# A change to a kernel

A Trainium2 kernel in Tile for eight cores. Each change is traced through the code before it is run; then its result is given, and at the end why.

## The inputs

From the reference program:

~~~python
kernel_name = 'mk_seq_preln_d1_jaxref_r4_4f69de'
~~~

The reference program's inputs, by name, type and shape, before any split over the cores:

~~~text
L0_attn_x: bfloat16 [16, 1024, 256]
L0_attn_Wq: bfloat16 [256, 256]
L0_attn_Wk: bfloat16 [256, 256]
L0_attn_Wv: bfloat16 [256, 256]
L0_attn_Wo: bfloat16 [256, 256]
L0_ffn_ln_g: bfloat16 [256]
L0_ffn_ln_b: bfloat16 [256]
L0_ffn_Wr: bfloat16 [256, 7]
L0_ffn_W1: bfloat16 [7, 256, 1024]
L0_ffn_W3: bfloat16 [7, 256, 1024]
L0_ffn_W2: bfloat16 [7, 1024, 256]
L0_ffn_W1s: bfloat16 [256, 1024]
L0_ffn_W3s: bfloat16 [256, 1024]
L0_ffn_W2s: bfloat16 [1024, 256]
~~~

## The kernel

This version passes the check below. Parts that the changes do not touch are left out, as marked.

~~~python
import numpy as np
import concourse.bass as bass
from concourse import mybir
from concourse.replica_groups import PhysicalAddress, get_dma_mask_from_physical
from concourse.libnrt import logical_to_physical_core_id
BF = mybir.dt.bfloat16
F16 = mybir.dt.float16
F32 = mybir.dt.float32
I32 = mybir.dt.int32
U32 = mybir.dt.uint32
ALU = mybir.AluOpType
ACTF = mybir.ActivationFunctionType
AX = mybir.AxisListType
NC = 8
D = 256
DFF = 1024
NE = 7
CAP = 732
EPS = 1e-5
NBLK = 17
NWIN = 16
Q0 = [0] + [64 + 63 * k for k in range(14)] + [929, 960]
WIN = list(range(16)) + [15]
GW = [0, 2, 4, 6, 8, 10, 12, 14, 15]
EORDER = (0, 4, 1, 2, 5, 3, 6)
GROUPS = [list(range(NC))]
def input_shard_spec():
    return {"L0_attn_x": (("core_a", "core_b", "hbm"), None, None)}
def _kstart(i):
    return 0 if i == 0 else (897 if i >= 15 else Q0[i] - 32)
def _pos(key):
    return key + key // 127
# ... lines 33 to 75 left out
def _rank_tables():
    w = np.zeros((NC, 64, 128), np.float32)
    for r in range(NC):
        for rr in range(NC):
            for jj in range(8):
                for j in range(8):
                    w[r, rr * 8 + jj, j * 16:j * 16 + 16] = float(jj < j or (jj == j and rr < r)) - 1.0
    return w
def kernel(tc, ins, outs):
# ... lines 85 to 100 left out
        R, b = g // 2, g % 2
# ... lines 102 to 110 left out
    z_d = nc.dram_tensor("z_rows", [2048, D], F16)
    k_d = [nc.dram_tensor(f"k_rows{b}", [2, 256, 1032], F16) for b in range(2)]
    q_d = [nc.dram_tensor(f"q_rows{b}", [2, 256, 1024], F16) for b in range(2)]
    r_d = nc.dram_tensor("r_rows", [2048 + 128, D], F16)
    c_d = [nc.dram_tensor(f"c_rows{b}", [16, 1024], F16) for b in range(2)]
    from contextlib import ExitStack
    with ExitStack() as es:
        cpool = es.enter_context(tc.tile_pool(name="const", bufs=1))
        wpool = es.enter_context(tc.tile_pool(name="wts", bufs=1))
        epool = es.enter_context(tc.tile_pool(name="ewts", bufs=2))
        pp = es.enter_context(tc.tile_pool(name="persist", bufs=1))
        sp = es.enter_context(tc.tile_pool(name="work", bufs=3))
        ps = es.enter_context(tc.tile_pool(name="psum", bufs=2, space=bass.MemoryType.PSUM))
        def ps_sc():
            return ps.tile([128, 2, 512], F32, tag="sc", name="ps_sc", bufs=2)
        def ps_mm():
            return ps.tile([128, 512], F32, tag="mm", name="ps_mm", bufs=3)
        def ps_o():
            return ps.tile([128, 512], F32, tag="mm", name="ps_o", bufs=3)
        def ps_tr(shape, dt=F16):
            return ps.tile(shape, dt, tag="tr", name="ps_tr", bufs=1)
        xs = []
        for b in range(2):
            xt = pp.tile([128, 8, D], BF, name=f"x{b}")
            nc.sync.dma_start(out=xt[:], in_=x_in[b, :, :].rearrange("(t p) d -> p t d", p=128))
            xs.append(xt)
        ct = cpool.tile([128, cols], BF, name="ct")
        nc.sync.dma_start(out=ct[:], in_=const_d[:, :])
        def C(k, n):
            return ct[:, offs[k]:offs[k] + n]
        ident = C("ident", 128)
        masks = C("masks", NBLK * 64).rearrange("p (m q) -> p m q", m=NBLK)
# ... lines 143 to 149 left out
        wqkvo = epool.tile([128, 4, 2, D], BF, tag="w1e", name="wqkvo")
        for n, nm in enumerate(("L0_attn_Wq", "L0_attn_Wk", "L0_attn_Wv", "L0_attn_Wo")):
            nc.sync.dma_start(out=wqkvo[:, n, :, :], in_=ins[nm][:, :].rearrange("(c p) h -> p c h", p=128))
        rk = cpool.tile([64, 128], F16, name="rk")
        nc.sync.dma_start(out=rk[:], in_=rank_d[bass.ds(pid * 64, 64), :])
        vt = cpool.tile([128, 161], F32, name="vt")
        nc.sync.dma_start(out=vt[:], in_=val_d[:, :])
        cd = cpool.tile([128, 16, 8], I32, name="cd")
        nc.sync.dma_start(out=cd[:], in_=code_d[:, :].rearrange("p (g e) -> p g e", g=16))
        gb = cpool.tile([128, 2, 2], BF, name="gb")
        gbf = cpool.tile([128, 2, 2], F32, name="gbf")
        nc.sync.dma_start(out=gb[:, 0, :], in_=ins["L0_ffn_ln_g"][:].rearrange("(c p) -> p c", p=128))
        nc.sync.dma_start(out=gb[:, 1, :], in_=ins["L0_ffn_ln_b"][:].rearrange("(c p) -> p c", p=128))
        nc.vector.tensor_copy(out=gbf[:], in_=gb[:])
        wr = cpool.tile([128, 2, NE], BF, name="wr")
        nc.sync.dma_start(out=wr[:], in_=ins["L0_ffn_Wr"][:, :].rearrange("(c p) e -> p c e", p=128))
        w1s = wpool.tile([128, 2, DFF], BF, name="w1s")
        w3s = wpool.tile([128, 2, DFF], BF, name="w3s")
        w2s = wpool.tile([128, 8, D], BF, name="w2s")
        nc.sync.dma_start(out=w1s[:], in_=ins["L0_ffn_W1s"][:, :].rearrange("(c p) f -> p c f", p=128))
        nc.sync.dma_start(out=w3s[:], in_=ins["L0_ffn_W3s"][:, :].rearrange("(c p) f -> p c f", p=128))
        nc.sync.dma_start(out=w2s[:], in_=ins["L0_ffn_W2s"][:, :].rearrange("(c p) f -> p c f", p=128))
        ident16 = cpool.tile([128, 128], F16, name="ident16")
        nc.vector.tensor_copy(out=ident16[:], in_=ident)
        ones = cpool.tile([128, 128], BF, name="ones")
        nc.vector.memset(ones[:], 1.0)
        pones = cpool.tile([64, 128], F16, name="pones")
        nc.gpsimd.memset(pones[:], 1.0)
        nones = cpool.tile([8, 128], F16, name="nones")
        nc.gpsimd.memset(nones[:], -1.0)
        runs = cpool.tile([8, 7, 32], F16, name="runs")
        nc.gpsimd.memset(runs[:], 1.0)
        nc.gpsimd.memset(runs[:, :, 0:1], 0.0)
        nexp = cpool.tile([128, 16], F32, name="nexp")
        nc.vector.memset(nexp[:], -0.5)
        ebase = cpool.tile([128, 16], F32, name="ebase")
        nc.vector.memset(ebase[:], float(np.e))
        pexp = cpool.tile([128, 1], F32, name="pexp")
        nc.vector.memset(pexp[:], 0.5)
        wT = wpool.tile([128, 3, 2, D], BF, name="wT")
# ... lines 190 to 195 left out
        woT = wpool.tile([128, 2, D], BF, name="woT")
        wop = wpool.tile([128, 2, 2, 128], BF, name="wop")
# ... lines 198 to 207 left out
        zrow = cpool.tile([128, D], F16, name="zrow")
        nc.gpsimd.memset(zrow[:], 0.0)
        def layernorm_scale(xt, eps_a, eps_b, tag):
            mv = sp.tile([128, 8, 2], F32, tag="mv", name="mv", bufs=2)
            for t in range(0, 8, 2):
                st = sp.tile([128, 2, 6], F32, tag="st", name="st", bufs=2)
# ... lines 214 to 217 left out
                if t % 4 == 2:
                    yield
            ve = sp.tile([128, 8], F32, tag="ve", name="ve", bufs=2)
            nc.vector.tensor_scalar(out=ve[:], in0=mv[:, :, 1], scalar1=eps_a, scalar2=eps_b, op0=ALU.mult, op1=ALU.add)
            rs = sp.tile([128, 8], F32, tag="rs", name="rs", bufs=2)
            nc.gpsimd.tensor_tensor(out=rs[:], in0=ve[:], in1=nexp[:, 0:8], op=ALU.pow)
            tag.append((mv, rs))
        def square(b, o, i):
            if b == 0:
                nc.scalar.activation(out=o, in_=i, func=ACTF.Square)
            else:
                nc.gpsimd.tensor_tensor(out=o, in0=i, in1=i, op=ALU.mult)
        x1r = []
        hold, last_load, zst = {}, {}, {}
        def prep(b):
            xt = xs[b]
            qeng = nc.scalar if b == 0 else nc.sync
            got = []
            for _ in layernorm_scale(xt, 1.0, EPS, got):
                pass
            mv, rs = got[0]
            z = sp.tile([128, 8, D], F16, tag="z", name="z", bufs=2)
            for t in range(8):
                eng = nc.gpsimd if (b == 1 or t in (2, 5)) else nc.vector
                eng.tensor_scalar(out=z[:, t, :], in0=xt[:, t, :], scalar1=mv[:, t, 0:1], scalar2=rs[:, t:t + 1],
                                  op0=ALU.subtract, op1=ALU.mult)
            yield
            hT = sp.tile([128, 2, 1032], F16, tag="hT", name="hT", bufs=2)
            for c in range(2):
# ... lines 247 to 252 left out
                nc.vector.tensor_copy(out=hT[:, c, 0:1024].rearrange("p (a k) -> p a k", a=8)[:, :, 127:128],
                                      in_=hT[:, c, 0:1].unsqueeze(1).to_broadcast([128, 8, 1]))
                yield
            qhl = sp.tile([128, 2, 2, 1024], F16, tag="wk", name="qhl", bufs=2)
            khl = sp.tile([128, 2, 2, 1032], F16, tag="wk", name="khl", bufs=2)
            for m in range(2):
                for s0, ns in ((0, 512), (512, 512), (1024, 8)):
                    pm = ps_mm()
                    for k in range(2):
                        nc.tensor.matmul(pm[:, 0:ns], lhsT=wT[:, 1, k, m * 128:(m + 1) * 128], rhs=hT[:, k, s0:s0 + ns],
# ... lines 263 to 266 left out
            for hl in range(2):
                nc.sync.dma_start(out=k_d[b][hl].rearrange("(m p) t -> p m t", p=128), in_=khl[:, hl, :, :])
            for m in range(2):
                for t0, na, nr in ((0, 4, 0), (508, 4, 0), (1016, 0, 8)):
                    pm = ps_mm()
                    ns = na * 127 + nr
                    for k in range(2):
# ... lines 274 to 283 left out
            k8 = pp.tile([128, 8, 1032], F16, tag="k8", name="k8", bufs=2)
            q8 = pp.tile([128, 8, 1024], F16, tag="q8", name="q8", bufs=2)
            for hl in range(2):
                qeng.dma_start(out=q_d[b][hl].rearrange("(m p) t -> p m t", p=128), in_=qhl[:, hl, :, :])
            for par in range(2):
                for kk in range(3):
                    r0 = par * 64 + kk * 16
                    nc.sync.dma_start(out=k8[r0:r0 + 16, :, :], in_=k_d[b][1 if kk == 2 else 0].rearrange("(j r d) t -> r d j t", r=2, d=16)[par])
                nc.sync.dma_start(out=k8[64 * par + 48:64 * par + 49, :, :], in_=ones_d[:, :].rearrange("p (j t) -> p j t", j=8))
            sq = sp.tile([128, 2, 1024], BF, tag="z", name="sq", bufs=2)
            st2 = sp.tile([16, 4], F32, tag="st2", name="st2", bufs=2)
# ... lines 295 to 298 left out
            for nn in range(2):
                for c in range(2):
                    nc.tensor.matmul(pk[0:16, nn, :], lhsT=qind[:, c, :], rhs=sq[:, c, nn * 512:(nn + 1) * 512], start=(c == 0), stop=(c == 1))
            nc.vector.reduce_max(out=st2[:, 0:1], in_=pk[0:16].rearrange("p a q -> p (a q)"), axis=AX.X)
            sq2 = sp.tile([128, 2, 1024], BF, tag="z", name="sq2", bufs=2)
            square(b, sq2[:], qhl[:, 0])
# ... lines 305 to 309 left out
            pqf = pq[0:16].rearrange("p a q -> p (a q)")
            nc.vector.reduce_max(out=st2[:, 1:2], in_=pqf, axis=AX.X)
            nc.vector.tensor_scalar_add(out=st2[:, 2:3], in0=st2[:, 1:2], scalar1=1e-12)
            nc.vector.reciprocal(out=st2[:, 2:3], in_=st2[:, 2:3])
            nc.vector.tensor_tensor(out=st2[:, 2:3], in0=st2[:, 2:3], in1=st2[:, 0:1], op=ALU.mult)
            nc.gpsimd.tensor_tensor(out=st2[:, 3:4], in0=st2[:, 2:3], in1=pexp[0:16, 0:1], op=ALU.pow)
            nc.vector.tensor_scalar_mul(out=st2[:, 3:4], in0=st2[:, 3:4], scalar1=-0.5)
            cf = sp.tile([16, 1024], F32, tag="z", name="cf", bufs=2)
            nc.vector.tensor_scalar(out=cf[:], in0=pqf, scalar1=st2[:, 1:2], scalar2=st2[:, 3:4], op0=ALU.add, op1=ALU.mult)
            cb = sp.tile([16, 1024], F16, tag="P", name="cb", bufs=5)
            nc.vector.tensor_scalar(out=cb[:], in0=cf[:], scalar1=300.0, scalar2=0.0, op0=ALU.add, op1=ALU.min)
            wpos = [_pos(_kstart(w)) for w in range(NWIN)]
            vW = pp.tile([128, NWIN, 16, 17], F16, tag="vW", name="vW", bufs=2)
# ... lines 323 to 342 left out
        def attention(b):
            k8, q8, vW, wpos, xt = hold[b]
            rall = sp.tile([128, NBLK + 1, 8], F32, tag="rec", name="rall", bufs=2)
            nc.gpsimd.memset(rall[:, NBLK, :], 1.0)
            def run(side, slow):
                AT = sp.tile([128, 2, 1024], F16, tag="AT", name="AT", bufs=1)
                Ps, As, Os = {}, {}, {}
                def stage_s(i):
                    pS = ps_sc()
                    pSh = pS[:].rearrange("p r (j q) -> p r j q", j=8)
                    p0 = wpos[WIN[i]]
                    for c in range(8):
                        for par in range(2):
                            rr = slice(64 * par, 64 * par + 49)
                            nc.tensor.matmul(pSh[:, par, c, :], lhsT=k8[rr, c, p0:p0 + 128], rhs=q8[rr, c, Q0[i]:Q0[i] + 64],
                                             start=True, stop=True)
                    P = sp.tile([128, 16, 64], BF, tag="P", name="P", bufs=5)
                    nc.scalar.activation(out=P[:].rearrange("p (c r) q -> p r c q", r=2), in_=pSh, func=ACTF.Exp, scale=0.25)
                    Ps[i] = P
                def stage_m(i):
                    P = Ps[i]
                    nv = 12
                    if nv < 16:
                        nc.gpsimd.tensor_tensor(out=P[:, nv:16, :], in0=P[:, nv:16, :], in1=masks[:, i:i + 1, :].to_broadcast([128, 16 - nv, 64]), op=ALU.mult)
                    nc.vector.tensor_tensor(out=P[:, 0:nv, :], in0=P[:, 0:nv, :], in1=masks[:, i:i + 1, :].to_broadcast([128, nv, 64]), op=ALU.mult)
                def stage_o(i):
                    P = Ps.pop(i)
                    pO = ps_o()
                    for j in range(8):
                        nc.tensor.matmul(pO[:, j * 34:(j + 1) * 34], lhsT=P[:, 2 * j:2 * j + 2, :].rearrange("p h q -> p (h q)"),
                                         rhs=vW[:, WIN[i], 2 * j:2 * j + 2, :].rearrange("p h d -> p (h d)"), start=True, stop=True)
                    Os[i] = pO
                def stage_n(i):
# ... lines 376 to 383 left out
                    A = sp.tile([128, 8, 16], F16, tag="A", name="A", bufs=5)
# ... lines 385 to 389 left out
                def stage_t(i):
                    A = As.pop(i)
                    pt = ps_tr([128, 2, 64])
                    nc.tensor.transpose(pt[:].rearrange("p a q -> p (a q)"), A[:].rearrange("p j d -> p (j d)"), ident16[:])
                    wd = 64 if i in (0, 15, 16) else 63
                    nc.vector.tensor_copy(out=AT[:, :, Q0[i]:Q0[i] + wd], in_=pt[:, :, 0:wd])
                def global_row():
# ... lines 397 to 404 left out
                    PG = sp.tile([128, ng, 16], BF, tag="PG", name="PG", bufs=1)
# ... lines 406 to 416 left out
                    Gt = sp.tile([16, 2, 8, 16], F16, tag="Gt", name="Gt", bufs=1)
# ... lines 418 to 423 left out
                    for par in range(2):
                        nc.tensor.matmul(pA[:, par:par + 1], lhsT=Gt[:, par, :, :].rearrange("p j d -> p (j d)"), rhs=ones[0:16, 0:1],
                                         start=True, stop=True)
                    nc.vector.tensor_copy(out=AT[:, :, 0:1], in_=pA[:, 0:2].unsqueeze(2))
                    yield
                glob = global_row()
                for i in range(NBLK + 5):
# ... lines 431 to 438 left out
                    if 3 <= i < NBLK + 3:
                        stage_o(i - 3)
                    if glob is not None and i >= 3:
                        next(glob, None)
                    for _ in range(3 if i < 3 else 2):
                        next(side, None)
                return AT
            def true_max():
                for q in range(4):
                    nc.sync.dma_start(out=c_d[b][:, q * 256:(q + 1) * 256], in_=zrow[0:16, :])
                for par in range(2):
                    nc.sync.dma_start(out=q8[64 * par + 48:64 * par + 49, :, :], in_=c_d[b][8 * par:8 * par + 8, :].unsqueeze(0))
                idf = sp.tile([128, 128], F32, tag="sl", name="idf", bufs=3)
                nc.vector.tensor_copy(out=idf[:], in_=ident)
                for i in range(NBLK):
                    pS = ps_sc()
                    pSh = pS[:].rearrange("p r (j q) -> p r j q", j=8)
                    p0 = wpos[WIN[i]]
                    for c in range(8):
                        for par in range(2):
                            rr = slice(64 * par, 64 * par + 49)
                            nc.tensor.matmul(pSh[:, par, c, :], lhsT=k8[rr, c, p0:p0 + 128], rhs=q8[rr, c, Q0[i]:Q0[i] + 64],
                                             start=True, stop=True)
                    nb = sp.tile([128, 64], F32, tag="sl", name="nb", bufs=3)
                    nc.vector.tensor_scalar(out=nb[:], in0=masks[:, i, :], scalar1=1e30, scalar2=-1e30, op0=ALU.mult, op1=ALU.add)
                    tm = sp.tile([128, 16, 64], F32, tag="wk", name="tm", bufs=2)
                    nc.vector.tensor_tensor(out=tm[:], in0=pS[:].rearrange("p r (j q) -> p (r j) q", q=64),
                                            in1=nb[:].unsqueeze(1).to_broadcast([128, 16, 64]), op=ALU.add)
                    mx = sp.tile([128, 8], F32, tag="ve", name="mx", bufs=2)
                    for hf in range(2):
                        pT = ps_mm()
                        for u in range(4):
                            nc.tensor.transpose(pT[:, u * 128:(u + 1) * 128],
                                                tm[:, hf * 8 + 2 * u:hf * 8 + 2 * u + 2, :].rearrange("p h q -> p (h q)"), idf[:])
                        nc.vector.reduce_max(out=mx[:, hf * 4:hf * 4 + 4], in_=pT[:].rearrange("p (u k) -> p u k", u=4), axis=AX.X)
                    m16 = sp.tile([128, 8], F16, tag="rs", name="m16", bufs=2)
                    nc.vector.tensor_scalar_mul(out=m16[:], in0=mx[:], scalar1=-1.0)
                    f0 = 1 if i == 0 else 0
                    wd = 64 if i in (0, 15, 16) else 63
                    cv = c_d[b].rearrange("(g cc) t -> cc t g", cc=2)
                    for cc in range(2):
                        nc.sync.dma_start(out=cv[cc, Q0[i] + f0:Q0[i] + wd, :], in_=m16[cc * 64 + f0:cc * 64 + wd, :])
                ng = len(GW)
                pG = ps_sc()
                for n, w in enumerate(GW):
                    for c in range(8):
                        for par in range(2):
                            rr = slice(64 * par, 64 * par + 49)
                            nc.tensor.matmul(pG[:, par, n * 8 + c:n * 8 + c + 1], lhsT=k8[rr, c, wpos[w]:wpos[w] + 128], rhs=q8[rr, c, 0:1],
                                             start=True, stop=True)
                nbg = sp.tile([128, ng], F32, tag="sl", name="nbg", bufs=3)
                nc.vector.tensor_scalar(out=nbg[:], in0=gmask, scalar1=1e30, scalar2=-1e30, op0=ALU.mult, op1=ALU.add)
                tg = sp.tile([128, 2, ng, 8], F32, tag="sl", name="tg", bufs=3)
                mg = sp.tile([128, 2, 8], F32, tag="mv", name="mg", bufs=2)
                for par in range(2):
                    nc.vector.tensor_tensor(out=tg[:, par], in0=pG[:, par, 0:ng * 8].rearrange("p (n j) -> p n j", j=8),
                                            in1=nbg[:].unsqueeze(2).to_broadcast([128, ng, 8]), op=ALU.add)
                    nc.vector.reduce_max(out=mg[:, par, :], in_=tg[:, par].rearrange("p n j -> p j n"), axis=AX.X)
                pT = ps_mm()
                nc.tensor.transpose(pT[0:16, 0:128], mg[:].rearrange("p r j -> p (r j)"), idf[:])
                gm1 = sp.tile([16, 1], F32, tag="ve", name="gm1", bufs=2)
                nc.vector.reduce_max(out=gm1[:], in_=pT[0:16, 0:128], axis=AX.X)
                gm16 = sp.tile([16, 1], F16, tag="rs", name="gm16", bufs=2)
                nc.vector.tensor_scalar_mul(out=gm16[:], in0=gm1[:], scalar1=-1.0)
                nc.sync.dma_start(out=c_d[b][:, 0:1], in_=gm16[:])
                for par in range(2):
                    nc.sync.dma_start(out=q8[64 * par + 48:64 * par + 49, :, :], in_=c_d[b][8 * par:8 * par + 8, :].unsqueeze(0))
            x1 = sp.tile([128, 8, D], F16, tag="z", name="x1", bufs=2)
            def oproj(AT):
                for t in range(0, 8, 2):
                    pm = ps_mm()
                    for u in range(2):
                        for par in range(2):
                            nc.tensor.matmul(pm[:, u * 256:(u + 1) * 256], lhsT=AT[:, par, (t + u) * 128:(t + u + 1) * 128], rhs=woT[:, par, :],
                                             start=(par == 0), stop=(par == 1))
                    nc.vector.tensor_tensor(out=x1[:, t:t + 2, :], in0=pm[:].rearrange("p (u d) -> p u d", u=2), in1=xt[:, t:t + 2, :], op=ALU.add)
            def send():
                xr = pp.tile([128, 8, D], F16, name=f"x1r_{b}")
                with tc.collective(replica_groups=GROUPS, shared_outs=[xr[:]], sems=1) as cc:
                    inc = cc.remote_dma_broadcast_einops(xr[:], x1[:], remote_sem=cc.sems[0], rearrange="R (S i) t f -> S (t i) R f", sizes={"i": 16})
                    cc.wait_inc(cc.sems[0], 16, acquire=[xr[:]])
                x1r.append(xr)
            return run, true_max, oproj, send, rall
        def flag(ralls):
            okr = sp.tile([128, 2], BF, tag="st2", name="okr", bufs=2)
            for b in range(2):
                okf = sp.tile([128, (NBLK + 1) * 8], BF, tag="sl", name="okf", bufs=3)
                nc.vector.tensor_scalar(out=okf[:], in0=ralls[b][:].rearrange("p i j -> p (i j)"), scalar1=1e33, scalar2=None, op0=ALU.is_le)
                nc.vector.tensor_reduce(out=okr[:, b:b + 1], in_=okf[:], axis=AX.X, op=ALU.min)
            pF = ps_mm()
            for b in range(2):
                nc.tensor.matmul(pF[0:1, 0:1], lhsT=okr[:, b:b + 1], rhs=ones[:, 0:1], start=(b == 0), stop=(b == 1))
            fi = sp.tile([1, 1], I32, tag="st2", name="fi", bufs=2)
            nc.vector.tensor_copy(out=fi[:], in_=pF[0:1, 0:1])
            return nc.values_load(fi[0:1, 0:1], min_val=0, max_val=256,
                                  skip_runtime_bounds_check_because="a count of 2 x 128 partitions")
        h2Ts = {}
        lg = pp.tile([128, 8, 2, 8], F32, name="lg")
        nc.vector.memset(lg[:, :, :, 7:8], -3.0e38)
        def norm2(b):
            xr = x1r[b]
            got = []
            for _ in layernorm_scale(xr, 1.0 + EPS, EPS * EPS, got):
                pass
            mv, rs = got[0]
            yield
            z2 = sp.tile([128, 8, D], F16, tag="z", name="z2", bufs=2)
            for t in range(8):
                eng = nc.gpsimd if t in (2, 5) else nc.vector
                eng.tensor_scalar(out=z2[:, t, :], in0=xr[:, t, :], scalar1=mv[:, t, 0:1], scalar2=rs[:, t:t + 1],
                                  op0=ALU.subtract, op1=ALU.mult)
            zst[b] = nc.sync.dma_start(out=z_d[b * 1024:(b + 1) * 1024, :].rearrange("(t p) d -> p t d", p=128), in_=z2[:])
            yield
            h2T = sp.tile([128, 2, 1032], F16, tag="hT", name="h2T", bufs=2)
            h2Ts[b] = h2T
            for c in range(2):
                pt = ps_tr([128, 1024])
                for t in range(8):
                    nc.tensor.transpose(pt[:, t * 128:(t + 1) * 128], z2[:, t, c * 128:(c + 1) * 128], ident16[:])
                nc.vector.tensor_scalar(out=h2T[:, c, 0:1024], in0=pt[:], scalar1=gbf[:, 0, c:c + 1],
                                        scalar2=gbf[:, 1, c:c + 1], op0=ALU.mult, op1=ALU.add)
                yield
            pl = ps_o()
            for t in range(8):
                for k in range(2):
                    nc.tensor.matmul(pl[:, t * 7:(t + 1) * 7], lhsT=h2T[:, k, t * 128:(t + 1) * 128], rhs=wr[:, k, :],
                                     start=(k == 0), stop=(k == 1))
            nc.vector.tensor_copy(out=lg[:, :, b, 0:7], in_=pl[:, 0:56].rearrange("p (t e) -> p t e", t=8))
            yield
        def delayed(n, gen):
            for _ in range(n):
                yield
            yield from gen
        ewt = {}
        def load_expert(e, small=False):
            if small:
                w = [epool.tile([128, 2048], BF, tag=f"w{i}e", name=f"w{i}e")[:] for i in (1, 3, 2)]
            elif e in (2, 3):
                tile = pp.tile([128, 3, 2048], BF, tag="k8", name="we", bufs=2)
                w = [tile[:, i, :] for i in range(3)]
            elif e in (4, 5):
                tile = pp.tile([128, 3, 2048], BF, tag="q8", name="we", bufs=2)
                w = [tile[:, i, :] for i in range(3)]
            else:
                w = [epool.tile([128, 2048], BF, tag=f"w{i}e", name=f"w{i}e")[:] for i in (1, 3, 2)]
            for i, nm in enumerate(("L0_ffn_W1", "L0_ffn_W3")):
                w[i] = w[i].rearrange("p (c f) -> p c f", c=2)
                nc.sync.dma_start(out=w[i], in_=ins[nm][e, :, :].rearrange("(c p) f -> p c f", p=128))
            w[2] = w[2].rearrange("p (c f) -> p c f", c=8)
            nc.sync.dma_start(out=w[2], in_=ins["L0_ffn_W2"][e, :, :].rearrange("(c p) f -> p c f", p=128))
            ewt[e] = w
        PEONLY = {mybir.EngineType.PE, mybir.EngineType.SP}
        with tc.manual_schedule(engines={mybir.EngineType.Activation, mybir.EngineType.SP}):
            for _ in prep(0):
                pass
        with tc.manual_schedule(engines=PEONLY):
            side = prep(1)
            run0, max0, oproj0, send0, rall0 = attention(0)
            oproj0(run0(side, False))
            for _ in side:
                pass
            run1, max1, oproj1, send1, rall1 = attention(1)
            AT1 = run1(iter(()), False)
            tc.mark_branch_hint_location("true_max", "LikelyTaken")
            good = flag((rall0, rall1))
            oproj1(AT1)
        with tc.If(good < 256, preferred_fallthrough_block=True, label="true_max"):
            max0()
            oproj0(run0(iter(()), True))
            max1()
            oproj1(run1(iter(()), True))
        send0()
        send1()
        def chain():
            lgi = lg[:].rearrange("p r b e -> p (r b e)").bitcast(I32)
            cdf = cd[:].rearrange("p g e -> p (g e)")
            kb = sp.tile([128, 128], I32, tag="P", name="kb", bufs=5)
            k2 = pp.tile([128, 128], I32, name="k2")
            nc.vector.tensor_scalar(out=kb[:], in0=lgi, scalar1=31, scalar2=7, op0=ALU.arith_shift_right, op1=ALU.bitwise_and)
            nc.vector.tensor_tensor(out=kb[:], in0=kb[:], in1=cdf, op=ALU.bitwise_xor)
            nc.vector.tensor_single_scalar(out=k2[:], in_=lgi, scalar=-8, op=ALU.bitwise_and)
            nc.vector.tensor_tensor(out=k2[:], in0=k2[:], in1=kb[:], op=ALU.bitwise_or)
            yield 0
            key = k2[:].bitcast(F32).rearrange("p (g e) -> p g e", g=16)
            m12 = pp.tile([128, 16, 2], F32, name="m12")
            oh = pp.tile([128, 16, 2, 7], BF, name="oh")
            ohx = sp.tile([128, 16, 8], F32, tag="P", name="ohx", bufs=5)
            nc.vector.reduce_max(out=m12[:, :, 0], in_=key, axis=AX.X)
            nc.vector.tensor_tensor(out=ohx[:], in0=key, in1=m12[:, :, 0:1].to_broadcast([128, 16, 8]), op=ALU.is_equal)
            nc.vector.tensor_copy(out=oh[:, :, 0, :], in_=ohx[:, :, 0:7])
            key2 = sp.tile([128, 16, 8], F32, tag="P", name="key2", bufs=5)
            nc.vector.scalar_tensor_tensor(out=key2[:], in0=ohx[:], scalar=-3.0e38, in1=key, op0=ALU.mult, op1=ALU.add)
            nc.vector.reduce_max(out=m12[:, :, 1], in_=key2[:, :, 0:7], axis=AX.X)
            yield 0
            nc.vector.tensor_tensor(out=oh[:, :, 1, :], in0=key2[:, :, 0:7], in1=m12[:, :, 1:2].to_broadcast([128, 16, 7]), op=ALU.is_equal)
            ohf = oh[:].rearrange("p g c e -> p (g c e)")
            pC = ps_o()
            nc.tensor.matmul(pC[0:8, 0:224], lhsT=piece, rhs=ohf, start=True, stop=True)
            cnt = pp.tile([8, 448], F16, name="cnt")
            nc.vector.tensor_copy(out=cnt[:, 0:224].rearrange("p (e c g) -> p g c e", e=7, c=2),
# ... lines 639 to 642 left out
            cT = pp.tile([64, 448], F16, name="cT")
            with tc.collective(replica_groups=GROUPS, shared_outs=[cT[:]], sems=1) as cc:
                cc.remote_dma_broadcast_einops(cT[:], cnt[:], remote_sem=cc.sems[0], repeat="R j c -> S (R j) c")
                cc.wait_inc(cc.sems[0], 16, acquire=[cT[:]])
            vals_t = vt[:, 0:160].rearrange("p (i k) -> p i k", k=5)
            gte = pp.tile([128, 16, 2], F32, name="gte")
# ... lines 649 to 654 left out
            ghi = pp.tile([128, 32], BF, name="ghi")
# ... lines 656 to 661 left out
            def order(t, k):
                return t[:, k * 224:(k + 1) * 224].rearrange("p (e c g) -> p g c e", e=7, c=2)
            def slots(p):
                return p[:, 0:224].rearrange("p (g c e) -> p g c e", g=16, c=2)
            pPL = ps_mm()
            nc.tensor.matmul(pPL[:, 0:224], lhsT=tri, rhs=ohf, start=True, stop=False)
            nc.tensor.matmul(slots(pPL), lhsT=nones[:], rhs=order(cnt, 0), start=False, stop=False)
            nc.tensor.matmul(slots(pPL), lhsT=pones[0:8, :], rhs=order(cnt, 1), start=False, stop=True)
            pPG = ps_mm()
            nc.tensor.matmul(pPG[:, 0:224], lhsT=trip, rhs=ohf, start=True, stop=False)
            nc.tensor.matmul(slots(pPG), lhsT=rk[:], rhs=order(cT, 0), start=False, stop=False)
            nc.tensor.matmul(slots(pPG), lhsT=pones[:], rhs=order(cT, 1), start=False, stop=True)
            kp = pp.tile([128, 224], BF, name="kp")
            nc.vector.scalar_tensor_tensor(out=kp[:], in0=pPG[:, 0:224], scalar=float(CAP), in1=ohf, op0=ALU.is_lt, op1=ALU.mult)
            yield 0
            lpx = sp.tile([128, 32, 7], F32, tag="sl", name="lpx", bufs=3)
            nc.vector.tensor_tensor(out=lpx[:].rearrange("p i e -> p (i e)"), in0=pPL[:, 0:224], in1=kp[:], op=ALU.mult)
            nc.vector.reduce_sum(out=lps[:], in_=lpx[:], axis=AX.X)
            kp3 = kp[:].rearrange("p (i e) -> p i e", e=7)
            for k in range(5):
                nc.vector.tensor_tensor(out=rv[:, :, k, :], in0=kp3, in1=vals_t[:, :, k:k + 1].to_broadcast([128, 32, 7]), op=ALU.mult)
            take_slots()
            ov = pp.tile([128, 1], F32, name="ov")
            ovb = pp.tile([128, 1], BF, name="ovb")
            nc.vector.reduce_max(out=ov[:], in_=lps[:], axis=AX.X)
            nc.vector.tensor_scalar(out=ovb[:], in0=ov[:], scalar1=128.0, scalar2=None, op0=ALU.is_ge)
            pF = ps_mm()
            nc.tensor.matmul(pF[0:1, 0:1], lhsT=ovb[:], rhs=ones[:, 0:1], start=True, stop=True)
            nc.vector.tensor_copy(out=ovi[:], in_=pF[0:1, 0:1])
            yield 0
        lps = pp.tile([128, 32], F32, name="lps")
        rv = sp.tile([128, 32, 5, 7], BF, tag="AT", name="rv", bufs=1)
        ovi = pp.tile([1, 1], I32, name="ovi")
        def take_slots():
            pI = ps_o()
            for i in range(32):
                L1 = sp.tile([128, 128], BF, tag="L1", name="L1", bufs=4)
                (nc.gpsimd if i % 5 == 4 else nc.vector).tensor_scalar(out=L1[:], in0=iota, scalar1=lps[:, i:i + 1], scalar2=None, op0=ALU.is_equal)
                nc.tensor.matmul(pI[:, 0:35], lhsT=L1[:], rhs=rv[:, i, :, :].rearrange("p k e -> p (k e)"), start=(i == 0), stop=(i == 31))
            iv = pp.tile([128, 5, 7], F32, name="iv")
            nc.vector.tensor_copy(out=iv[:].rearrange("p k e -> p (k e)"), in_=pI[:, 0:35])
            fg = pp.tile([128, 7], F32, name="fg")
            fs = pp.tile([128, 7], F32, name="fs")
            gt_s = pp.tile([128, 7], F32, name="gt_s")
            idg = pp.tile([128, 7], U32, name="idg")
            ids = pp.tile([128, 7], U32, name="ids")
            nc.vector.scalar_tensor_tensor(out=fg[:], in0=iv[:, 1, :], scalar=128.0, in1=iv[:, 0, :], op0=ALU.mult, op1=ALU.add)
            nc.vector.tensor_copy(out=idg[:], in_=fg[:])
            nc.vector.tensor_scalar(out=fs[:], in0=iv[:, 4, :], scalar1=-1.0, scalar2=1.0, op0=ALU.mult, op1=ALU.add)
            nc.vector.scalar_tensor_tensor(out=fs[:], in0=fs[:], scalar=vt[:, 160:161], in1=fg[:], op0=ALU.mult, op1=ALU.add)
            nc.vector.tensor_copy(out=ids[:], in_=fs[:])
            nc.vector.tensor_tensor(out=gt_s[:], in0=iv[:, 2, :], in1=iv[:, 3, :], op=ALU.add)
            res.update(idg=idg, ids=ids, gt_s=gt_s)
        res = {}
        def routed(e):
            w1e, w3e, w2e = ewt[e]
            xg = sp.tile([128, D], F16, tag="xg", name="xg", bufs=2)
            nc.gpsimd.indirect_dma_start(out=xg[:], out_offset=None, in_=z_d[:, :],
                                         in_offset=bass.IndirectOffsetOnAxis(ap=res["idg"][:, e:e + 1], axis=0))
            pt = ps_tr([128, 2, 128])
            for c in range(2):
                nc.tensor.transpose(pt[:, c, :], xg[:, c * 128:(c + 1) * 128], ident16[:])
            xeT = sp.tile([128, 2, 128], F16, tag="xeT", name="xeT", bufs=2)
            for c in range(2):
                nc.vector.tensor_scalar(out=xeT[:, c, :], in0=pt[:, c, :], scalar1=gbf[:, 0, c:c + 1],
                                        scalar2=gbf[:, 1, c:c + 1], op0=ALU.mult, op1=ALU.add)
            act = sp.tile([128, 8, 128], BF, tag="P", name="acte", bufs=5)
            for f4 in range(2):
                pm = ps_sc()
                for ab, w in ((0, w1e), (1, w3e)):
                    for f in range(4):
                        ff = f4 * 4 + f
                        for k in range(2):
                            nc.tensor.matmul(pm[:, ab, f * 128:(f + 1) * 128], lhsT=w[:, k, ff * 128:(ff + 1) * 128], rhs=xeT[:, k, :],
                                             start=(k == 0), stop=(k == 1))
                sl = sp.tile([128, 512], BF, tag="sl", name="sl", bufs=3)
                nc.scalar.activation(out=sl[:], in_=pm[:, 0, :], func=ACTF.Silu)
                nc.vector.tensor_tensor(out=act[:, f4 * 4:f4 * 4 + 4, :].rearrange("p f q -> p (f q)"), in0=pm[:, 1, :], in1=sl[:], op=ALU.mult)
            py = ps_mm()
            for f in range(8):
                nc.tensor.matmul(py[:, 0:256], lhsT=act[:, f, :], rhs=w2e[:, f, :], start=(f == 0), stop=(f == 7))
            ye = sp.tile([128, D], F16, tag="ye", name="ye", bufs=2)
            nc.vector.tensor_scalar(out=ye[:], in0=py[:, 0:256], scalar1=res["gt_s"][:, e:e + 1], scalar2=None, op0=ALU.mult)
            nc.gpsimd.indirect_dma_start(out=r_d[:, :], out_offset=bass.IndirectOffsetOnAxis(ap=res["ids"][:, e:e + 1], axis=0),
                                         in_=ye[:], in_offset=None, compute_op=ALU.add)
        def shared(n):
            b, t0 = n // 2, (n % 2) * 4
            act = sp.tile([128, 8, 512], BF, tag="wk", name="act", bufs=2)
            pend = None
            for f in range(9):
                new = None
                if f < 8:
                    pm = ps_sc()
                    for ab, w in ((0, w1s), (1, w3s)):
                        for k in range(2):
                            nc.tensor.matmul(pm[:, ab, :], lhsT=w[:, k, f * 128:(f + 1) * 128], rhs=h2Ts[b][:, k, t0 * 128:t0 * 128 + 512],
                                             start=(k == 0), stop=(k == 1))
                    sl = sp.tile([128, 512], BF, tag="sl", name="sl", bufs=3)
                    nc.scalar.activation(out=sl[:], in_=pm[:, 0, :], func=ACTF.Silu)
                    new = (f, pm, sl)
                if pend is not None:
                    fp, pmp, slp = pend
                    nc.vector.tensor_tensor(out=act[:, fp, :], in0=pmp[:, 1, :], in1=slp[:], op=ALU.mult)
                pend = new
                yield
            for t in range(0, 4, 2):
                py = ps_mm()
                for u in range(2):
                    for f in range(8):
                        nc.tensor.matmul(py[:, u * 256:(u + 1) * 256], lhsT=act[:, f, (t + u) * 128:(t + u + 1) * 128], rhs=w2s[:, f, :],
                                         start=(f == 0), stop=(f == 7))
                xv = x1r[b][:, t0 + t:t0 + t + 2, :]
                nc.vector.tensor_tensor(out=xv, in0=py[:].rearrange("p (u d) -> p u d", u=2), in1=xv, op=ALU.add)
                yield
        def finish(cc, n):
            b, t0 = n // 2, (n % 2) * 4
            R = Rs[b][:, t0:t0 + 4, :]
            yo = sp.tile([128, 4, D], BF, tag="P", name="yo", bufs=5)
            nc.vector.tensor_tensor(out=yo[:], in0=x1r[b][:, t0:t0 + 4, :], in1=R, op=ALU.add)
            rcv = rcvs[n]
            for arm in tc.SwitchCoreId([mybir.EngineType.Pool], n=256):
                rank = arm.logical % 8
                base = arm.logical - rank
                phys = [logical_to_physical_core_id(base + k, arm.node_id_4) for k in range(8)]
                dst = PhysicalAddress.from_phys(phys[0], node_id=arm.node_id_4)
                cc.remote_dma(rcv[:, :, :].rearrange("t (j r i) d -> r j i t d", j=8, i=16)[rank], yo[:], remote_sem=cc.sems[n], pid=dst.pnc, routing_id=dst.rid,
                              dma_engine_mask=get_dma_mask_from_physical(arm.pa.phys, dst.phys))
                if rank == 0:
                    total = sum(bin(get_dma_mask_from_physical(p, dst.phys)).count("1") for p in phys)
                    cc.wait_inc(cc.sems[n], total, acquire=[rcv[:, :, :]])
            with tc.If(pid == 0):
                for t in range(4):
                    nc.sync.dma_start(out=out[2 * (t0 + t) + b, :, :].rearrange("(p k) d -> p (k d)", p=128),
                                      in_=rcv[t, :, :].rearrange("(p k) d -> p (k d)", p=128))
        nc.sync.dma_start(out=r_d[:, :].rearrange("(t p) d -> p t d", p=128), in_=zrow[:].unsqueeze(1).to_broadcast([128, 17, D]))
        def both(*gens):
            for g in gens:
                yield from g
        with tc.issue_after(last_load[1].ins):
            load_expert(0)
            load_expert(1)
        sh = both(shared(0), shared(1))
        with tc.manual_schedule(engines={mybir.EngineType.PE, mybir.EngineType.DVE, mybir.EngineType.SP}):
            n0, n1 = norm2(0), norm2(1)
            next(n0)
            next(n1)
# ... lines 808 to 810 left out
            next(n0)
            next(n0)
            next(sh)
            for k in both(n1, chain()):
                for _ in range(1 if k is None else k):
                    next(sh, None)
        with tc.issue_after(zst[0].ins):
            for e in (4, 2, 5, 3):
                load_expert(e)
        load_expert(6)
        for _ in sh:
            pass
        for e in EORDER[:-1]:
            routed(e)
        tc.mark_branch_hint_location("more_slots", "LikelyTaken")
        routed(EORDER[-1])
        over = nc.values_load(ovi[0:1, 0:1], min_val=0, max_val=128,
                              skip_runtime_bounds_check_because="a count of 128 partitions")
        with tc.If(over > 0, preferred_fallthrough_block=True, label="more_slots"):
            with tc.For_i(0, 5, 1):
                nc.vector.tensor_scalar_add(out=lps[:], in0=lps[:], scalar1=-128.0)
                take_slots()
                for e in range(NE):
                    load_expert(e, True)
                    routed(e)
        rcvs = [nc.dram_tensor(f"rcv{n}", [4, 1024, D], BF) for n in range(4)]
        Rs = []
        for b in range(2):
            R = sp.tile([128, 8, D], F16, tag="z", name="Rt", bufs=2)
            nc.sync.dma_start(out=R[:], in_=r_d[b * 1024:(b + 1) * 1024, :].rearrange("(t p) d -> p t d", p=128))
            Rs.append(R)
        with tc.collective(replica_groups=GROUPS, shared_outs=[t[:, :, :] for t in rcvs], sems=4) as cc:
            finish(cc, 0)
            finish(cc, 1)
            for _ in shared(2):
                pass
            finish(cc, 2)
            for _ in shared(3):
                pass
            finish(cc, 3)
~~~

## The check

Each version is built for the chip and then run in the instruction-level simulator with its race detector on. The run must end, and the outputs must be finite and agree with the reference within bounds. A version can fail by a data race, a semaphore race, a deadlock, NaN or inf, wrong values, a read of memory that it has not written, or a refusal by the build. The simulator fills memory that was never written with NaN and refuses most reads of bytes that still belong to an earlier tile. Tile gives a tile its slot at its first write; tiles of one tag take their slots in the order in which the code first writes them, while other ready work may be reordered; a deadlock over slots is found when the kernel is built. The race detector takes semaphore waits and drains, with what follows from them, as order. Queue order serves between TensorE's matmuls and transposes, except in the row-tile case below; on another engine it does not order a compute instruction's write after an earlier compute instruction's read, whatever the distance. It also counts as data races, when nothing orders them, two engines on one PSUM bank and 32-partition quadrant, reads included; two matmuls from different row tiles of one tiling mode into one bank and quadrant; and two Pool instructions in which different Q7 cores both read or both write the same 16 partitions, the cores being counted from each operand's start partition. A wait on an engine's compute instruction covers its earlier compute instructions. Most reads of SBUF or PSUM bytes last written under another tensor's name are refused, padding included.

## Change 1, to the kernel above

~~~diff
--- before.py
+++ after.py
@@ -227,8 +227,7 @@
                 nc.scalar.activation(out=o, in_=i, func=ACTF.Square)
             else:
                 nc.gpsimd.tensor_tensor(out=o, in0=i, in1=i, op=ALU.mult)
-        x1r = []
-        hold, last_load, zst = {}, {}, {}
+        x1r, hold, last_load, zst = {}, {}, {}, {}
         def prep(b):
             xt = xs[b]
             qeng = nc.scalar if b == 0 else nc.sync
@@ -517,21 +516,14 @@
                 with tc.collective(replica_groups=GROUPS, shared_outs=[xr[:]], sems=1) as cc:
                     inc = cc.remote_dma_broadcast_einops(xr[:], x1[:], remote_sem=cc.sems[0], rearrange="R (S i) t f -> S (t i) R f", sizes={"i": 16})
                     cc.wait_inc(cc.sems[0], 16, acquire=[xr[:]])
-                x1r.append(xr)
+                x1r[b] = xr
             return run, true_max, oproj, send, rall
+        okr = pp.tile([128, 3], BF, name="okr")
         def flag(ralls):
-            okr = sp.tile([128, 2], BF, tag="st2", name="okr", bufs=2)
             for b in range(2):
                 okf = sp.tile([128, (NBLK + 1) * 8], BF, tag="sl", name="okf", bufs=3)
                 nc.vector.tensor_scalar(out=okf[:], in0=ralls[b][:].rearrange("p i j -> p (i j)"), scalar1=1e33, scalar2=None, op0=ALU.is_le)
                 nc.vector.tensor_reduce(out=okr[:, b:b + 1], in_=okf[:], axis=AX.X, op=ALU.min)
-            pF = ps_mm()
-            for b in range(2):
-                nc.tensor.matmul(pF[0:1, 0:1], lhsT=okr[:, b:b + 1], rhs=ones[:, 0:1], start=(b == 0), stop=(b == 1))
-            fi = sp.tile([1, 1], I32, tag="st2", name="fi", bufs=2)
-            nc.vector.tensor_copy(out=fi[:], in_=pF[0:1, 0:1])
-            return nc.values_load(fi[0:1, 0:1], min_val=0, max_val=256,
-                                  skip_runtime_bounds_check_because="a count of 2 x 128 partitions")
         h2Ts = {}
         lg = pp.tile([128, 8, 2, 8], F32, name="lg")
         nc.vector.memset(lg[:, :, :, 7:8], -3.0e38)
@@ -598,15 +590,8 @@
             for _ in side:
                 pass
             run1, max1, oproj1, send1, rall1 = attention(1)
-            AT1 = run1(iter(()), False)
-            tc.mark_branch_hint_location("true_max", "LikelyTaken")
-            good = flag((rall0, rall1))
-            oproj1(AT1)
-        with tc.If(good < 256, preferred_fallthrough_block=True, label="true_max"):
-            max0()
-            oproj0(run0(iter(()), True))
-            max1()
-            oproj1(run1(iter(()), True))
+            oproj1(run1(iter(()), False))
+        flag((rall0, rall1))
         send0()
         send1()
         def chain():
@@ -682,16 +667,27 @@
                 nc.vector.tensor_tensor(out=rv[:, :, k, :], in0=kp3, in1=vals_t[:, :, k:k + 1].to_broadcast([128, 32, 7]), op=ALU.mult)
             take_slots()
             ov = pp.tile([128, 1], F32, name="ov")
-            ovb = pp.tile([128, 1], BF, name="ovb")
             nc.vector.reduce_max(out=ov[:], in_=lps[:], axis=AX.X)
-            nc.vector.tensor_scalar(out=ovb[:], in0=ov[:], scalar1=128.0, scalar2=None, op0=ALU.is_ge)
-            pF = ps_mm()
-            nc.tensor.matmul(pF[0:1, 0:1], lhsT=ovb[:], rhs=ones[:, 0:1], start=True, stop=True)
-            nc.vector.tensor_copy(out=ovi[:], in_=pF[0:1, 0:1])
+            nc.vector.tensor_scalar(out=okr[:, 2:3], in0=ov[:], scalar1=128.0, scalar2=None, op0=ALU.is_lt)
             yield 0
         lps = pp.tile([128, 32], F32, name="lps")
         rv = sp.tile([128, 32, 5, 7], BF, tag="AT", name="rv", bufs=1)
-        ovi = pp.tile([1, 1], I32, name="ovi")
+        def all_good():
+            pF = ps_mm()
+            nc.tensor.matmul(pF[0:3, 0:16], lhsT=okr[:], rhs=ones[:, 0:16], start=True, stop=True)
+            mine = pp.tile([3, 16], F32, name="mine")
+            nc.vector.tensor_copy(out=mine[:], in_=pF[0:3, 0:16])
+            every = pp.tile([24, 16], F32, name="every")
+            with tc.collective(replica_groups=GROUPS, shared_outs=[every[:]], sems=1) as cc:
+                cc.remote_dma_broadcast_einops(every[:], mine[:], remote_sem=cc.sems[0], repeat="R p c -> S (R p) c")
+                cc.wait_inc(cc.sems[0], 16, acquire=[every[:]])
+            evb = pp.tile([24, 1], BF, name="evb")
+            nc.vector.tensor_copy(out=evb[:], in_=every[:, 0:1])
+            pF = ps_mm()
+            nc.tensor.matmul(pF[0:1, 0:1], lhsT=evb[:], rhs=ones[0:24, 0:1], start=True, stop=True)
+            fi = pp.tile([1, 1], I32, name="fi")
+            nc.vector.tensor_copy(out=fi[:], in_=pF[0:1, 0:1])
+            return fi
         def take_slots():
             pI = ps_o()
             for i in range(32):
@@ -820,25 +816,18 @@
         load_expert(6)
         for _ in sh:
             pass
-        for e in EORDER[:-1]:
+        fi = all_good()
+        for e in EORDER:
             routed(e)
-        tc.mark_branch_hint_location("more_slots", "LikelyTaken")
-        routed(EORDER[-1])
-        over = nc.values_load(ovi[0:1, 0:1], min_val=0, max_val=128,
-                              skip_runtime_bounds_check_because="a count of 128 partitions")
-        with tc.If(over > 0, preferred_fallthrough_block=True, label="more_slots"):
-            with tc.For_i(0, 5, 1):
-                nc.vector.tensor_scalar_add(out=lps[:], in0=lps[:], scalar1=-128.0)
-                take_slots()
-                for e in range(NE):
-                    load_expert(e, True)
-                    routed(e)
         rcvs = [nc.dram_tensor(f"rcv{n}", [4, 1024, D], BF) for n in range(4)]
         Rs = []
-        for b in range(2):
-            R = sp.tile([128, 8, D], F16, tag="z", name="Rt", bufs=2)
-            nc.sync.dma_start(out=R[:], in_=r_d[b * 1024:(b + 1) * 1024, :].rearrange("(t p) d -> p t d", p=128))
-            Rs.append(R)
+        def load_r():
+            Rs.clear()
+            for b in range(2):
+                R = sp.tile([128, 8, D], F16, tag="z", name="Rt", bufs=2)
+                nc.sync.dma_start(out=R[:], in_=r_d[b * 1024:(b + 1) * 1024, :].rearrange("(t p) d -> p t d", p=128))
+                Rs.append(R)
+        load_r()
         with tc.collective(replica_groups=GROUPS, shared_outs=[t[:, :, :] for t in rcvs], sems=4) as cc:
             finish(cc, 0)
             finish(cc, 1)
@@ -848,3 +837,32 @@
             for _ in shared(3):
                 pass
             finish(cc, 3)
+        good = nc.values_load(fi[0:1, 0:1], min_val=0, max_val=3072,
+                              skip_runtime_bounds_check_because="a count of 3 x 8 x 128 partitions")
+        with tc.If(good < 3072):
+            for b in range(2):
+                for _ in prep(b):
+                    pass
+                run, true_max, oproj, send, _ = attention(b)
+                true_max()
+                oproj(run(iter(()), True))
+                send()
+            for b in range(2):
+                for _ in norm2(b):
+                    pass
+            nc.sync.dma_start(out=r_d[:, :].rearrange("(t p) d -> p t d", p=128), in_=zrow[:].unsqueeze(1).to_broadcast([128, 17, D]))
+            for _ in chain():
+                pass
+            with tc.For_i(0, 6, 1):
+                take_slots()
+                for e in range(NE):
+                    load_expert(e, True)
+                    routed(e)
+                nc.vector.tensor_scalar_add(out=lps[:], in0=lps[:], scalar1=-128.0)
+            for n in range(4):
+                for _ in shared(n):
+                    pass
+            load_r()
+            with tc.collective(replica_groups=GROUPS, shared_outs=[t[:, :, :] for t in rcvs], sems=4) as cc:
+                for n in range(4):
+                    finish(cc, n)
~~~

### Trace

1. The diff, hunk by hunk.
 - `x1r` becomes a dict; `send` stores `x1r[b] = xr`.
 - `okr` becomes a persistent `[128, 3]` BF tile. `flag` only writes columns 0 and 1; its matmul, `fi` and load go.
 - The `true_max` If and its hint go; `oproj1` follows `run1`, then `flag` runs outside the manual schedule.
 - `chain` writes `okr[:, 2:3]` with `is_lt`; `ovb`, its matmul and `ovi` go.
 - `all_good` is new: PSUM tag "mm", tiles `mine`, `every`, `evb`, `fi`, and one broadcast with one semaphore.
 - The `more_slots` If and its loop go; `load_r` wraps the R loads.
 - A tail is added after the four `finish` calls: `values_load`, then `tc.If(good < 3072)` redoing `prep`, `attention`, `send`, `norm2`, `chain`, a For_i of 6 trips, `shared`, `load_r` and `finish`.

2. Names and dict. `send0` runs with b = 0 and `send1` with b = 1, so keys 0 and 1 exist before `norm2(0)` reads `x1r[b]`. In the If, `send()` for each b precedes `norm2`. No missing key.

3. `okr` and the count. Is every column written before `lhsT=okr[:]`? Columns 0 and 1 come from `flag`, column 2 from `chain`, which is exhausted by `for k in both(n1, chain())` before `all_good()` is called. The matmul has K = 128, M = 3, N = 16 and writes `pF[0:3, 0:16]`, 64 bytes of one bank. Each entry is at most 128. `every` holds 8 x 3 = 24 rows; `evb` in BF represents each integer up to 128 exactly, and the last matmul sums 24 x 128 = 3072. The condition `good < 3072` is false exactly when all cores are good, and all cores get the same value, so they take the same side. This closes on the arithmetic.

4. Operand legality in `all_good`. `mine` is copied from PSUM to SBUF by VectorE and the broadcast source is SBUF, as the Trainium skill's PSUM page requires, since DMA cannot reach PSUM. `fi` is a `[1, 1]` I32 written by VectorE and read by `values_load`. Both matmul operands are BF. Nothing is refused here on the printed lines.

5. Removed waits. With the `true_max` If gone, `send0` depends on `x1` through the tile writes of `oproj0`; Tile tracks those. The loop over extra slots moves into the tail. The tail's first trip calls `take_slots()` before decrementing `lps`, and six trips cover bases 0, 128, ... 640, so 768 places against a cap of 732. The values are right in form, and `chain` calling `take_slots` beforehand adds nothing to `r_d`.

6. Slots in the tail, tag by tag, in order of first writes.
 - "k8" and "q8", two slots each: the two attention tiles of the first pass, then experts 2 and 3, or 4 and 5, then the tail's two. The expert tiles were last read in `routed(e)` for `EORDER`, ahead of the If. They can be released.
 - "hT", two slots: `h2Ts[0]` and `h2Ts[1]` are last read as old tiles in `shared(2)` and `shared(3)` of the first pass; the tail's `norm2` replaces the entries. No later reader of the old ones.
 - "z": the first R tiles are last read in `finish(cc, 1)` and `finish(cc, 3)`, ahead of the If. Also free.
 - `x1r_0`, one slot: the old `xr` is last read in the first pass's `finish`. The new one may follow.

7. Tag "AT", one slot. Its tiles are `AT = sp.tile([128, 2, 1024], F16, tag="AT", name="AT", bufs=1)` made at each `run`, and `rv = sp.tile([128, 32, 5, 7], BF, tag="AT", name="rv", bufs=1)`. Who holds the slot, trip by trip?
 - First writes 1 and 2: the AT of `run0`, then the AT of `run1`; each is released after its `oproj`.
 - First write 3: `rv`, in the first `chain`, by `nc.vector.tensor_tensor(out=rv[:, :, k, :], ...)`. It is read by `take_slots`.
 - First write 4: the AT of the tail's `run(iter(()), True)` for b = 0, for instance by `nc.vector.tensor_copy(out=AT[:, :, Q0[i]:Q0[i] + wd], ...)`.
 Before first write 4 can get the slot, `rv` must be released, which depends on all accessors of `rv`.

8. Does `rv` have accessors after that point? The line creating `rv` stands once, outside `chain`, and is untouched. `chain` and `take_slots` close over that one object. In the tail, `for _ in chain(): pass` writes the same `rv` again, and the For_i's `take_slots()` reads `rhs=rv[:, i, :, :]`. So the last accessor of `rv` is inside the For_i, after both tail runs.

9. Can the tail's `chain` get there without the AT? Its key comes from `lg`, written by `norm2(b)`, which reads `x1r[b]`, filled by `send()` from `x1`, written by `oproj(run(...))`, whose matmuls read `AT`. The cycle is AT needs the slot of `rv`; `rv` is released after the second `chain` and the loop; these need AT. Would another slot break it? `bufs=1` leaves none. Would reordering break it? The data chain inside the If does not allow it. Would the untaken branch save it? The slots are assigned at the build, for the code in the If as well, so `good` equal to 3072 does not matter.

10. Check against the kernel before. There the redone `run0` and `run1` stood before `send0`, hence before the first write of `rv`, and after `rv` no AT was made; the `more_slots` loop only reread `rv`. The order AT, AT, AT, AT, rv had no tile after `rv` on the tag. The change puts ATs between two uses of one `rv`, so the earlier order gives no cover.

11. Remaining places, briefly. `rall` in "rec" has two slots, and the old ones are last read by `flag`, ahead of the tail. `lps` and `lg` have tags of their own. `last_load` and parts of `prep` lie in left-out lines; nothing in the finding rests on them. Collectives nested in an If are not ruled on by any printed line.

12. Weighing. `all_good`, the dict and the tail's slot count hold. The one fault is the single "AT" slot, certain on every schedule and met at the build. Forecast: a deadlock over slots, reported when the kernel is built.

Verdict before the run: it deadlocks (chance of passing: 5 in 100).

### Result

The version deadlocked.

~~~text
concourse.bass_interp.DeadlockException: Deadlock detected!
Tile nb_6946 (needed by I-6947, InstTensorScalarPtr from kernel.py::462) is waiting for a slot of tag 'sl' of pool 'work' (bufs=3); all of that tag's slots are held by idf_6851, nb_6870, nb_6908.
Tile AT_5778 (needed by I-6074, InstTensorCopy from kernel.py::394) is waiting for a slot of tag 'AT' (without tag= or offset=, a tile's tag is its name) of pool 'work' (bufs=1); all of that tag's slots are held by rv_2311.
Tile ps_tr_6124 (needed by I-6125, InstMatmult from kernel.py::392) is waiting for a slot of tag 'tr' of pool 'psum' (bufs=1); all of that tag's slots are held by ps_tr_6072.
Tile ps_o_6328 (needed by I-6329, InstMatmult from kernel.py::371) is waiting for a slot of tag 'mm' of pool 'psum' (bufs=3); all of that tag's slots are held by ps_mm_6181, ps_o_6252, ps_o_6290.
Tile A_6285 (needed by I-6286, InstTensorTensor from kernel.py::386) is waiting for a slot of tag 'A' (without tag= or offset=, a tile's tag is its name) of pool 'work' (bufs=5); all of that tag's slots are held by A_6077, A_6129, A_6167, A_6209, A_6247.
Tile P_6392 (needed by I-6393, InstActivation from kernel.py::359) is waiting for a slot of tag 'P' (without tag= or offset=, a tile's tag is its name) of pool 'work' (bufs=5); all of that tag's slots are held by P_6202, P_6240, P_6278, P_6316, P_6354.
Tile ps_sc_6451 (needed by I-6452, InstMatmult from kernel.py::356) is waiting for a slot of tag 'sc' of pool 'psum' (bufs=2); all of that tag's slots are held by ps_sc_6375, ps_sc_6413.
If the tiles on a line above must be live at the same time, raise bufs= for their tag or give some of them another tag.
Core 0, ins I-6126, InstTensorCopy from kernel.py::394 deadlocked waiting for instruction I-6125, InstMatmult from kernel.py::392 to complete in instruction I-6126
Core 0, ins I-6163, InstMatmult from kernel.py::392 deadlocked waiting for instruction I-6125, InstMatmult from kernel.py::392 to start in instruction I-6163
[cut]
~~~

## Why change 1 failed

Another version passed the same check. Against the failing version:

~~~diff
--- before.py
+++ after.py
@@ -662,6 +662,8 @@
             lpx = sp.tile([128, 32, 7], F32, tag="sl", name="lpx", bufs=3)
             nc.vector.tensor_tensor(out=lpx[:].rearrange("p i e -> p (i e)"), in0=pPL[:, 0:224], in1=kp[:], op=ALU.mult)
             nc.vector.reduce_sum(out=lps[:], in_=lpx[:], axis=AX.X)
+            rv = sp.tile([128, 32, 5, 7], BF, tag="AT", name="rv", bufs=1)
+            res["rv"] = rv
             kp3 = kp[:].rearrange("p (i e) -> p i e", e=7)
             for k in range(5):
                 nc.vector.tensor_tensor(out=rv[:, :, k, :], in0=kp3, in1=vals_t[:, :, k:k + 1].to_broadcast([128, 32, 7]), op=ALU.mult)
@@ -671,7 +673,6 @@
             nc.vector.tensor_scalar(out=okr[:, 2:3], in0=ov[:], scalar1=128.0, scalar2=None, op0=ALU.is_lt)
             yield 0
         lps = pp.tile([128, 32], F32, name="lps")
-        rv = sp.tile([128, 32, 5, 7], BF, tag="AT", name="rv", bufs=1)
         def all_good():
             pF = ps_mm()
             nc.tensor.matmul(pF[0:3, 0:16], lhsT=okr[:], rhs=ones[:, 0:16], start=True, stop=True)
@@ -689,6 +690,7 @@
             nc.vector.tensor_copy(out=fi[:], in_=pF[0:1, 0:1])
             return fi
         def take_slots():
+            rv = res["rv"]
             pI = ps_o()
             for i in range(32):
                 L1 = sp.tile([128, 128], BF, tag="L1", name="L1", bufs=4)
~~~

The decisive line of the message is "Tile AT_5778 ... is waiting for a slot of tag 'AT' ... held by rv_2311", a tag with `bufs=1`. In the failing version `rv` is made once, beside `lps`. The first `chain()` writes it. The new tail then calls `oproj(run(iter(()), True))`, whose `AT` needs that slot, and after it `chain()` and the For_i's `take_slots()`, which write and read the same `rv` object. So `rv_2311` stays live past the tail's two AT tiles. Yet the tail's `chain()` needs `lg` from `norm2`, `x1r` from `send`, and `x1` from `oproj`, which reads that AT. Each side waits for the other.

The rule is Tile's, stated with the check: a tile takes its slot at its first write, and the message shows the holder. The other lines likely back up behind it: the copy for `AT_5778` in `stage_t` is stuck, so `ps_tr`, `A`, `ps_o`, `P` and `ps_sc` fill, and the second `true_max`'s `nb_6946` queues behind tiles of tag 'sl'.

The repair makes `rv` inside `chain`, so each call has its own tile, and `take_slots` fetches the current one by `rv = res["rv"]`. The first tile's last reader is now the first `take_slots`, before the tail. That cures the cycle.

On a chip. The build stops while the instructions are being ordered, so no program exists and nothing reaches a chip.

The trace in hindsight. The forecast was right. Steps 7 to 9 decided it, and the message's AT line names the very pair. One statement is false: step 6 has `h2Ts[0]` and `h2Ts[1]` last read in `shared(2)` and `shared(3)`, but by `b, t0 = n // 2, (n % 2) * 4` both of those read `h2Ts[1]`, and the old `h2Ts[0]` is last read in `shared(1)`; that is still ahead of the tail, so the forecast does not change. Step 6 passes over 'sl' and 'P', on which the message shows tiles waiting, and 'wk', which the printed lines do not name. The later pass settles the doubt of step 11 about "Collectives nested in an If" for the build and this run; the tail's own values, if its branch was not taken, are not run.

To carry over. When code that allocates tiles is called a second time, list each single-slot tag in first-write order and look for a tile created once outside the repeated code whose later uses surround another tile of that tag that those uses depend on.
